# Phase B schedule: layer-norm statistics moved one round earlier, engine orders rearranged, PSUM bank assignment rewritten

A Trainium2 kernel in raw Bass, reviewed for correctness before it was run.

## The reference

~~~python
import numpy as np
import jax
import jax.numpy as jnp
def _softmax(x, axis=-1):
    return jax.nn.softmax(x, axis=axis)
def _gelu(x):
    return jax.nn.gelu(x, approximate=True)
def _silu(x):
    return jax.nn.silu(x)
def _sigmoid(x):
    return jax.nn.sigmoid(x)
def _layernorm(x, axis=-1, eps=1e-05):
    m = jnp.mean(x, axis=axis, keepdims=True)
    v = jnp.var(x, axis=axis, keepdims=True)
    return (x - m) / jnp.sqrt(v + eps)
def _scatter_add(tgt, idx, src, axis=0):
    return tgt.at[idx].add(src)
def _segment_sum(src, seg, n):
    return jax.ops.segment_sum(src, seg, n)
kernel_name = 'mk_cond_resid_d4_seqx_r2_c9856a'
def setup_inputs(seed: int=0):
    np.random.seed(seed)
    _w = jnp.asarray
    def _rec_inputs():
        import jax
        import jax.numpy as jnp
        _rk = jax.random.key(seed)
        x = -0.000125 + 0.9999 * jax.random.normal(jax.random.fold_in(_rk, 1), (4, 1024, 512), jnp.float32)
        _lenS = 1024 - jax.random.randint(jax.random.fold_in(_rk, 7), (4,), 0, max(1, 1024 // 4) + 1, jnp.int32)
        _lenS2 = 1024 - jax.random.randint(jax.random.fold_in(_rk, 8), (4,), 0, max(1, 1024 // 4) + 1, jnp.int32)
        itok_B_0_15 = jax.random.randint(jax.random.fold_in(_rk, 11), (4,), 0, 16, jnp.int32)
        itok_B_0_7 = jax.random.randint(jax.random.fold_in(_rk, 12), (4,), 0, 8, jnp.int32)
        condB_tauraws = -5.74692 + 0.777674 * jax.random.normal(jax.random.fold_in(_rk, 13), (4,), jnp.float32)
        cond_256 = -0.000235209 + 0.019331 * jax.random.normal(jax.random.fold_in(_rk, 14), (4, 128), jnp.float32)
        condB_bn2 = jnp.zeros((4,), jnp.float32)
        cond_1024 = -4.10585e-05 + 0.0199478 * jax.random.normal(jax.random.fold_in(_rk, 16), (4, 512), jnp.float32)
        return (x, itok_B_0_15, itok_B_0_7, condB_tauraws, cond_256, condB_bn2, cond_1024)
    x, itok_B_0_15, itok_B_0_7, condB_tauraws, cond_256, condB_bn2, cond_1024 = _rec_inputs()
    def _L0_cond_setup():
        import jax, jax.numpy as jnp
        import numpy as np
        B, N, DIM = (32, 512, 512)
        HID = 2048
        PART = 128
        OUT = 512
        SHARED = OUT - PART
        E = 16
        key = jax.random.key(seed)
        ks = jax.random.split(key, 8)
        s = 0.02
        return {'x': jax.random.normal(ks[0], (B, N, DIM), dtype=jnp.float32), 'indices': jax.random.randint(ks[1], (B,), 0, E, dtype=jnp.int64), 'fc1_w': jax.random.normal(ks[2], (HID, DIM), dtype=jnp.float32) * s, 'fc1_b': jnp.zeros((HID,), dtype=jnp.float32), 'fc2_w': jax.random.normal(ks[3], (SHARED, HID), dtype=jnp.float32) * s, 'fc2_b': jnp.zeros((SHARED,), dtype=jnp.float32), 'experts_w': jax.random.normal(ks[4], (E, PART, HID), dtype=jnp.float32) * s, 'experts_b': jnp.zeros((E, PART), dtype=jnp.float32)}
    _L0_cond_all = _L0_cond_setup()
    _L0_cond_in = {k: v for k, v in _L0_cond_all.items() if k in ('fc1_w', 'fc1_b', 'fc2_w', 'fc2_b', 'experts_w', 'experts_b')}
    del _L0_cond_all
    def _L1_cond_setup():
        import jax, jax.numpy as jnp
        import numpy as np
        S, O, H = (8, 512, 512)
        B, N = (32, 256)
        key = jax.random.key(seed)
        k1, k2, k3, k4 = jax.random.split(key, 4)
        x = jax.random.normal(k1, (B, N, H), dtype=jnp.float32)
        subject_id = jax.random.randint(k2, (B,), 0, S)
        wbound = jnp.sqrt(2.0 / 6.0) * jnp.sqrt(3.0 / H)
        weight = jax.random.uniform(k3, (S, O, H), minval=-wbound, maxval=wbound, dtype=jnp.float32)
        bbound = 1.0 / jnp.sqrt(H)
        bias = jax.random.uniform(k4, (S, O), minval=-bbound, maxval=bbound, dtype=jnp.float32)
        return {'x': x, 'subject_id': subject_id, 'weight': weight, 'bias': bias}
    _L1_cond_all = _L1_cond_setup()
    _L1_cond_in = {k: v for k, v in _L1_cond_all.items() if k in ('weight', 'bias')}
    del _L1_cond_all
    def _L2_cond_setup():
        import jax, jax.numpy as jnp
        import numpy as np
        import math
        B, T, E, D = (4, 1024, 512, 4)
        def _tau_init(t):
            a = 0.1 ** (1.0 / max(t - 1, 1))
            tt = -math.log(max(a, 1e-10))
            return math.log(math.exp(tt) - 1 + 1e-10)
        def causal_ema(b, tau_raw):
            alpha = jnp.exp(-jax.nn.softplus(tau_raw)).astype(b.dtype)
            def step(h, bt):
                h = alpha * h + bt
                return (h, h)
            h0 = jnp.zeros((b.shape[0], b.shape[2]), b.dtype)
            _, hs = jax.lax.scan(step, h0, jnp.swapaxes(b, 0, 1))
            return jnp.swapaxes(hs, 0, 1)
        key = jax.random.key(seed)
        ks = jax.random.split(key, 10)
        s = 0.02
        return {'x': jax.random.normal(ks[0], (B, T, E), jnp.float32), 'tau_ctx': jnp.float32(_tau_init(max(T // 2, 4))), 'tau_raws': jnp.array([_tau_init(max(T // 2 ** i, 2)) for i in range(D)], jnp.float32), 'Wg': jax.random.normal(ks[1], (E, 2 * E), jnp.float32) * s, 'bg': jnp.full((E,), -0.5, jnp.float32), 'Wn1': jax.random.normal(ks[2], (E // 4, E), jnp.float32) * s, 'bn1': jnp.zeros((E // 4,), jnp.float32), 'Wn2': jax.random.normal(ks[3], (D, E // 4), jnp.float32) * s, 'bn2': jnp.zeros((D,), jnp.float32), 'blend': jax.random.normal(ks[4], (D, E), jnp.float32) * s, 'Wsoma': jax.random.normal(ks[5], (E, E), jnp.float32) * s, 'bsoma': jnp.zeros((E,), jnp.float32), 'Wtemp': jax.random.normal(ks[6], (E, E), jnp.float32) * s, 'btemp': jnp.zeros((E,), jnp.float32), 'Wout': jax.random.normal(ks[7], (E, E), jnp.float32) * s, 'gamma': jnp.ones((E,), jnp.float32), 'beta': jnp.zeros((E,), jnp.float32)}
    _L2_cond_all = _L2_cond_setup()
    _L2_cond_in = {k: v for k, v in _L2_cond_all.items() if k in ('tau_ctx', 'Wg', 'bg', 'Wn1', 'bn1', 'Wsoma', 'bsoma', 'Wtemp', 'btemp', 'Wout', 'gamma', 'beta')}
    del _L2_cond_all
    def _L3_cond_setup():
        import jax, jax.numpy as jnp
        import numpy as np
        INPUT_DIM = 512
        OUTPUT_DIM = 512
        NUM_CATEGORIES = 16
        B, S = (32, 256)
        key = jax.random.key(seed)
        kx, kw, kb, ki = jax.random.split(key, 4)
        k = 1.0 / np.sqrt(INPUT_DIM)
        x = jax.random.normal(kx, (B, S, INPUT_DIM), dtype=jnp.float32)
        weight = jax.random.uniform(kw, (NUM_CATEGORIES, INPUT_DIM, OUTPUT_DIM), dtype=jnp.float32, minval=-k, maxval=k)
        bias = jax.random.uniform(kb, (NUM_CATEGORIES, OUTPUT_DIM), dtype=jnp.float32, minval=-k, maxval=k)
        emb_ids = jax.random.randint(ki, (B,), 0, NUM_CATEGORIES, dtype=jnp.int64)
        return {'x': x, 'emb_ids': emb_ids, 'weight': weight, 'bias': bias}
    _L3_cond_all = _L3_cond_setup()
    _L3_cond_in = {k: v for k, v in _L3_cond_all.items() if k in ('weight', 'bias')}
    del _L3_cond_all
    return {'x': x, 'itok_B_0_15': itok_B_0_15, 'itok_B_0_7': itok_B_0_7, 'condB_tauraws': condB_tauraws, 'cond_256': cond_256, 'condB_bn2': condB_bn2, 'cond_1024': cond_1024, 'L0_cond_fc1_w': _L0_cond_in['fc1_w'], 'L0_cond_fc1_b': _L0_cond_in['fc1_b'], 'L0_cond_fc2_w': _L0_cond_in['fc2_w'], 'L0_cond_fc2_b': _L0_cond_in['fc2_b'], 'L0_cond_experts_w': _L0_cond_in['experts_w'], 'L0_cond_experts_b': _L0_cond_in['experts_b'], 'L1_cond_weight': _L1_cond_in['weight'], 'L1_cond_bias': _L1_cond_in['bias'], 'L2_cond_tau_ctx': _L2_cond_in['tau_ctx'], 'L2_cond_Wg': _L2_cond_in['Wg'], 'L2_cond_bg': _L2_cond_in['bg'], 'L2_cond_Wn1': _L2_cond_in['Wn1'], 'L2_cond_bn1': _L2_cond_in['bn1'], 'L2_cond_Wsoma': _L2_cond_in['Wsoma'], 'L2_cond_bsoma': _L2_cond_in['bsoma'], 'L2_cond_Wtemp': _L2_cond_in['Wtemp'], 'L2_cond_btemp': _L2_cond_in['btemp'], 'L2_cond_Wout': _L2_cond_in['Wout'], 'L2_cond_gamma': _L2_cond_in['gamma'], 'L2_cond_beta': _L2_cond_in['beta'], 'L3_cond_weight': _L3_cond_in['weight'], 'L3_cond_bias': _L3_cond_in['bias']}
def reference(x, itok_B_0_15, itok_B_0_7, condB_tauraws, cond_256, condB_bn2, cond_1024, L0_cond_fc1_w, L0_cond_fc1_b, L0_cond_fc2_w, L0_cond_fc2_b, L0_cond_experts_w, L0_cond_experts_b, L1_cond_weight, L1_cond_bias, L2_cond_tau_ctx, L2_cond_Wg, L2_cond_bg, L2_cond_Wn1, L2_cond_bn1, L2_cond_Wsoma, L2_cond_bsoma, L2_cond_Wtemp, L2_cond_btemp, L2_cond_Wout, L2_cond_gamma, L2_cond_beta, L3_cond_weight, L3_cond_bias):
    import jax
    import jax.numpy as jnp
    def _L0_cond_ref(x, indices, fc1_w, fc1_b, fc2_w, fc2_b, experts_w, experts_b):
        import jax, jax.numpy as jnp
        import numpy as np
        B, N, DIM = (32, 512, 512)
        HID = 2048
        PART = 128
        OUT = 512
        SHARED = OUT - PART
        E = 16
        h = jax.nn.gelu(jnp.einsum('bnd,hd->bnh', x, fc1_w) + fc1_b, approximate=False)
        shared = jnp.einsum('bnh,sh->bns', h, fc2_w) + fc2_b
        We = experts_w[indices]
        be = experts_b[indices]
        expert_x = jnp.einsum('bnh,bph->bnp', h, We) + be[:, None, :]
        return jnp.concatenate([shared, expert_x], axis=-1)
    def _L1_cond_ref(x, subject_id, weight, bias):
        import jax, jax.numpy as jnp
        import numpy as np
        S, O, H = (8, 512, 512)
        B, N = (32, 256)
        W = weight[subject_id]
        b = bias[subject_id]
        y = jnp.einsum('bnh,boh->bno', x, W) + b[:, None, :]
        return y
    def _L2_cond_ref(x, tau_ctx, tau_raws, Wg, bg, Wn1, bn1, Wn2, bn2, blend, Wsoma, bsoma, Wtemp, btemp, Wout, gamma, beta):
        import jax, jax.numpy as jnp
        import numpy as np
        import math
        B, T, E, D = (4, 1024, 512, 4)
        def _tau_init(t):
            a = 0.1 ** (1.0 / max(t - 1, 1))
            tt = -math.log(max(a, 1e-10))
            return math.log(math.exp(tt) - 1 + 1e-10)
        def causal_ema(b, tau_raw):
            alpha = jnp.exp(-jax.nn.softplus(tau_raw)).astype(b.dtype)
            def step(h, bt):
                h = alpha * h + bt
                return (h, h)
            h0 = jnp.zeros((b.shape[0], b.shape[2]), b.dtype)
            _, hs = jax.lax.scan(step, h0, jnp.swapaxes(b, 0, 1))
            return jnp.swapaxes(hs, 0, 1)
        ctx = causal_ema(x, tau_ctx)
        gate_in = jnp.concatenate([x, ctx], axis=-1)
        wg = jax.nn.sigmoid(jnp.einsum('btc,ec->bte', gate_in, Wg) + bg)
        gated = x * wg
        h1 = jax.nn.gelu(jnp.einsum('btc,hc->bth', x, Wn1) + bn1, approximate=False)
        mod = 0.5 + jax.nn.sigmoid(jnp.einsum('bth,dh->btd', h1, Wn2) + bn2)
        traces = jax.vmap(lambda tau, m: causal_ema(gated * m[..., None], tau))(tau_raws, jnp.moveaxis(mod, -1, 0))
        blend_w = jax.nn.softmax(blend, axis=0)
        temporal = jnp.einsum('dbtc,dc->btc', traces, blend_w)
        gate = jax.nn.sigmoid(jnp.einsum('btc,ec->bte', temporal, Wtemp) + btemp)
        soma = jax.nn.gelu(jnp.einsum('btc,ec->bte', x, Wsoma) + bsoma, approximate=False)
        out = jnp.einsum('btc,ec->bte', soma * gate, Wout)
        mu = out.mean(-1, keepdims=True)
        var = out.var(-1, keepdims=True)
        return (out - mu) / jnp.sqrt(var + 1e-05) * gamma + beta
    def _L3_cond_ref(x, emb_ids, weight, bias):
        import jax, jax.numpy as jnp
        import numpy as np
        INPUT_DIM = 512
        OUTPUT_DIM = 512
        NUM_CATEGORIES = 16
        B, S = (32, 256)
        ids = emb_ids.reshape(-1).astype(jnp.int32)
        w = weight[ids]
        b = bias[ids]
        return jnp.einsum('bsi,bij->bsj', x, w) + b[:, None, :]
    x = x + _L0_cond_ref(x, itok_B_0_15, L0_cond_fc1_w, L0_cond_fc1_b, L0_cond_fc2_w, L0_cond_fc2_b, L0_cond_experts_w, L0_cond_experts_b)
    x = x + _L1_cond_ref(x, itok_B_0_7, L1_cond_weight, L1_cond_bias)
    x = x + _L2_cond_ref(x, L2_cond_tau_ctx, condB_tauraws, L2_cond_Wg, L2_cond_bg, L2_cond_Wn1, L2_cond_bn1, cond_256, condB_bn2, cond_1024, L2_cond_Wsoma, L2_cond_bsoma, L2_cond_Wtemp, L2_cond_btemp, L2_cond_Wout, L2_cond_gamma, L2_cond_beta)
    x = x + _L3_cond_ref(x, itok_B_0_15, L3_cond_weight, L3_cond_bias)
    return x
_drawn_inputs = setup_inputs
def setup_inputs(seed=0):
    import zlib
    import numpy as np
    out = dict(_drawn_inputs(seed))
    spreads = {'condB_bn2': (0.0, 2.0),
     'L0_cond_fc1_b': (0.0, 0.1),
     'L0_cond_fc2_b': (0.0, 0.1),
     'L0_cond_experts_b': (0.0, 0.1),
     'L2_cond_bg': (-0.5, 0.6),
     'L2_cond_bn1': (0.0, 2.0),
     'L2_cond_bsoma': (0.0, 0.1),
     'L2_cond_btemp': (0.0, 0.794),
     'L2_cond_gamma': (1.0, 0.2),
     'L2_cond_beta': (0.0, 0.1)}
    factors = {'condB_tauraws': 8.0,
     'cond_256': 8.0,
     'cond_1024': 24.949,
     'L2_cond_Wn1': 8.0,
     'L3_cond_bias': 3.974}
    for name, (base, spread) in spreads.items():
        noise = np.random.default_rng([zlib.crc32(name.encode()), seed]).standard_normal(out[name].shape)
        drawn = base * np.exp(spread * noise) if base else spread * noise
        out[name] = jnp.asarray(drawn.astype(out[name].dtype))
    for name, factor in factors.items():
        out[name] = (out[name] * factor).astype(out[name].dtype)
    return out
~~~

## The kernel before

This version passed the check below.

Parts that the change does not touch are left out, as marked.

~~~python
import numpy as np
import concourse.bass as bass
from concourse import mybir
from contextlib import ExitStack
F32 = mybir.dt.float32
F32R = mybir.dt.float32r
I32 = mybir.dt.int32
ALU = mybir.AluOpType
ACT = mybir.ActivationFunctionType
AX = mybir.AxisListType
P = 128
B, SEQ, DIM = 4, 1024, 512
HID, EXPERTS, SUBJECTS = 2048, 16, 8
TAUS = 4
TOK = 512
HALVES = SEQ // TOK
NT = B * HALVES
KC = DIM // P
HC = HID // P
SH = KC - 1
KIB = 1024
SMALL = dict(fc1_b=HC, fc2_b=KC - 1, taus=1 + TAUS, blend=KC * TAUS, wn2=TAUS, bn1=1, bn2=1, bg=KC, bsoma=KC,
             btemp=KC, gamma=KC, beta=KC)
def build(nc, x, tok16, tok8, small, fc1_w, fc2_w, exp_w, exp_b, l1_w, l1_b, wg, wn1, wsoma, wtemp, wout,
          l3_w, l3_b, out):
    x2_dram = nc.dram_tensor("x2_dram", [NT, P, KC, TOK], F32, kind="Internal").ap()
    mod_dram = nc.dram_tensor("mod_dram", [NT, TAUS, TOK], F32, kind="Internal").ap()
    ctx = ExitStack()
    with ctx:
# ... lines 30 to 38 left out
        def sem(name):
            return ctx.enter_context(nc.semaphore(name))
        NB = KC + SH + 1
        CHUNK_KIB = 2 * NB * P * 4 // KIB
# ... lines 43 to 76 left out
        small_sb = const("small_sb", sum(SMALL.values()))
        at = dict(zip(SMALL, np.cumsum([0] + list(SMALL.values())).tolist()))
        (fc1_b_sb, fc2_b_sb, tau_sb, blend_sb, wn2_sb, bn1_sb, bn2_sb, bg_sb, bsoma_sb, btemp_sb, gamma_sb,
         beta_sb) = [small_sb[:, at[k]:at[k] + n] for k, n in SMALL.items()]
# ... lines 81 to 93 left out
        bank = [ctx.enter_context(nc.psum_tensor(f"bank{i}", [P, TOK], F32)) for i in range(8)]
        acc = bank[0:KC]
        RING_A = bank[KC:8]
# ... lines 97 to 125 left out
        s_pe = {k: sem("s_pe_" + k) for k in
                ("L1", "N1", "SO", "MO", "WG", "TE", "OU", "SS", "RB", "L3")}
        s_x2hi = sem("s_x2hi")
        s_x2lo = sem("s_x2lo")
# ... lines 130 to 170 left out
        UNITS = NT * HC
        CONST_UNIT = HC + 10
        L1_UNIT = 5
        SPLIT_UNIT = HC - KC
        STAGES = []
        def stage_weights(parts, hi, lo, unit, free=None, center=False):
            STAGES.append((parts, hi, lo, unit, free, center))
            return len(STAGES)
        def blocks(n):
            return lambda st: st[:, :].rearrange("p (c n) -> p c n", n=P)[:, n[0]:n[1], :]
# ... lines 181 to 183 left out
        for j in range(HC):
            unit = j - 2 if j >= 2 else -1
            fc1_staged[j] = stage_weights([(blocks((0, KC)), lambda e, s, j=j: fc1_w[j])],
                                          wa[:, j, 0, 0:KC, :], wa[:, j, 1, 0:KC, :], unit)
# ... lines 188 to 192 left out
        for b in range(B):
            if b:
                for q in range(0, HC, KC):
                    t = HALVES * b - 1
                    n = stage_weights([(blocks((0, KC)), lambda e, s, b=b, q=q:
                                        exp_w[bass.ds(e[b], 1), :, q:q + KC, :].rearrange("e p a n -> p (e a) n"))],
                                      wa[:, q:q + KC, 0, NB - 1, :], wa[:, q:q + KC, 1, NB - 1, :],
                                      HC * t + q + KC + 3, (s_fc2, HC * t + q + KC))
                    for j in range(q, q + KC):
                        exp_staged[b, j] = n
            for c in range(KC):
                l1_staged[b] = stage_weights(
                    [(whole, lambda e, s, b=b, c=c: l1_w[bass.ds(s[b], 1), :, c:c + 1, :]
                      .rearrange("e p c n -> p (e c n)"))],
                    l1_hl[:, c, 0, :], l1_hl[:, c, 1, :],
                    HALVES * HC * b + L1_UNIT + KC + c if b else HC - 2 + c,
                    (s_pe["L1"], KC * HALVES * b) if b else None)
        b_staged = {}
        for name, dram, hl, kib, n_in in (("WG", wg, wg_hl, 32, 2 * KC), ("N1", wn1, wn1_hl, 64, 1),
                                          ("SO", wsoma, wsoma_hl, 96, KC), ("TE", wtemp, wtemp_hl, 184, KC),
                                          ("OU", wout, wout_hl, 112, KC)):
            for c in range(n_in):
                chunk = kib // CHUNK_KIB + c // 2
                src = lambda e, s, d=dram, c=c: d[:, c, :]
                if name == "N1":
                    hi, lo = [hl[:, a, :, :].rearrange("p c n -> p (c n)") for a in range(2)]
                    src = lambda e, s, d=dram: d.rearrange("p c n -> p (c n)")
                else:
                    hi, lo = hl[:, c, 0, :], hl[:, c, 1, :]
                unit, free = UNITS - HC + chunk + 3, (s_fc2, UNITS - HC + chunk + 1)
                if name == "TE":
                    free = (s_pe["L1"], KC * NT)
                if name in ("TE", "OU"):
                    unit = UNITS + 2 + (c if name == "TE" else KC + c) // 2
                b_staged[name, c] = stage_weights([(whole, src)], hi, lo, unit, free, center=name == "OU")
            b_staged[name] = b_staged[name, n_in - 1]
        staged_count, loaded = [0, 0], []
        for n, entry in enumerate(STAGES):
            staged_count[n % 2] += 16 * len(entry[0])
            loaded.append((s_st[n % 2], staged_count[n % 2]))
        centered = [n for n, entry in enumerate(STAGES) if entry[5]]
        split_behind = {}
        for n, entry in enumerate(STAGES):
            split_behind.setdefault(entry[3], []).append(n)
        assert [n for u in sorted(split_behind) for n in split_behind[u]] == list(range(len(STAGES)))
        assert max(u for u in split_behind if u < UNITS + 2) == UNITS
        CHUNKS = dict(L1=KC, N1=1, SO=KC, MO=1, WG=KC, TE=KC, OU=KC, SS=1, RB=1, L3=KC)
        LAG = dict(N1=0, MO=0, WG=0, SO=0, TE=1, OU=1, SS=2, RB=2, L3=2)
        READ = dict(L1=s_x2, N1=s_h1, SO=s_soma, MO=s_mod, WG=s_gated, TE=s_spk, SS=s_std, RB=s_z, L3=s_y)
        def chunk_read(k, i, m):
            if k == "fc1":
                return s_hlo, i + 1
            if k == "fc2":
                return s_x1, KC * i + m + 1
            if k == "OU":
                return (s_ssq, SH * i + m) if m else (s_sq, KC * i + 1)
            return READ[k], KC * (i + 1) if k == "RB" else CHUNKS[k] * i + m + 1
        def blended(q):
            n, d = divmod(q, TAUS)
            return (s_blend, (TAUS - 1) * n + d) if d else (s_blend0, n + 1)
        def chunks(k, ms=None):
            return [(k, LAG[k], m) for m in (range(CHUNKS[k]) if ms is None else ms)]
        def four(k, lag):
            return [(k, lag, m) for m in range(KC)]
        def rounds(steps, behind, first, last=None):
            had = set(first).union(*behind.values())
            order = list(first)
            for r in range(1, NT + 2):
                order += [(k, r - lag, m) for k, lag, m in (last if last and r == NT + 1 else steps)
                          if 0 <= r - lag < NT and (k, r - lag, m) not in had]
            return order
        LAST = NT - 1
        PE_A = {UNITS - 4: [("N1", 0, 0)], UNITS - 3: [("MO", 0, 0)]}
        for m in range(KC):
            PE_A[UNITS - 2 + m] = [("WG", 0, m)]
        PE_ORDER = rounds(
            chunks("N1") + [("WX", 0, 0)] + chunks("MO") + chunks("TE", [0]) + chunks("SS") + chunks("TE", [1]) +
            chunks("RB") + chunks("TE", [2, 3]) + [("WX", 0, 1), ("WX", 0, 2)] + chunks("WG") + chunks("OU") +
            chunks("L3") + chunks("SO"),
            PE_A, four("L1", LAST) + chunks("SO"))
        ACT_A = {UNITS - 5: [("X2H", 0, 0), ("X2H", 0, 1)],
                 UNITS - 4: [("X2H", 0, 2), ("X2H", 0, 3), ("CTXH", 0, 0), ("CTXH", 0, 1)],
                 UNITS - 3: [("N1", 0, 0), ("CTXH", 0, 2), ("CTXH", 0, 3)],
                 UNITS - 2: [("MO", 0, 0)],
                 UNITS - 1: [("WG", 0, 0), ("BL", 0, 0)],
                 UNITS: [("WG", 0, 1), ("BL", 0, 1), ("WG", 0, 2)] + four("X1H", LAST) + [("WG", 0, 3)]}
        ACT_ORDER = rounds(
            chunks("N1") + chunks("MO") + chunks("TE", [0]) + chunks("SS") + chunks("TE", [1, 2, 3]) +
            four("CTXH", 0) + four("SPKH", 1) + [("WG", 0, 0), ("BL", 0, 0)] + four("W3H", 2) +
            [("WG", 0, 1), ("WG", 0, 2), ("BL", 0, 1), ("WG", 0, 3)] + four("X3H", 2) +
            [("OU", 1, 0), ("BL", 0, 2), ("OU", 1, 1), ("OU", 1, 2), ("OU", 1, 3), ("BL", 0, 3),
             ("TEMPH", 0, 0), ("TEMPH", 0, 1), ("TEMPH", 0, 2), ("SO", 0, 0), ("TEMPH", 0, 3)] +
            chunks("SO", [1, 2, 3]) + four("X2H", -1),
            ACT_A,
            [("BL", 0, 2), ("ST TE", 0, 0), ("ST TE", 0, 1), ("SO", 0, 0), ("BL", 0, 3)] + chunks("SO", [1, 2, 3]) + [("ST TE", 0, 2), ("ST TE", 0, 3)] +
            four("X2H", 1) + four("TEMPH", 0) + [("N1", 1, 0)] + four("CTXH", 1) +
            [("MO", 1, 0), ("ST OU", 0, 0), ("ST OU", 0, 1)] + four("TE", 0) + [("ST OU", 0, 2), ("ST OU", 0, 3)])
        V_A = {UNITS - 5: [("X2L", 0, 0), ("X2L", 0, 1)],
               UNITS - 4: [("X2L", 0, 2), ("X2L", 0, 3), ("CTX", 0, 0)],
               UNITS - 3: [("CTX", 0, 1)],
               UNITS - 1: [("WG", 0, 0)],
               UNITS: [("WG", 0, 1)] + four("X1", LAST) + four("X1L", LAST)}
        V_ORDER = rounds(
            [("SS", 2, 0), ("SPK", 1, 0), ("SPK", 1, 1), ("Z", 2, 0), ("Z", 2, 1), ("X3", 2, 0), ("Z", 2, 2),
             ("X3", 2, 1), ("Z", 2, 3), ("X3", 2, 2), ("X3", 2, 3), ("SPK", 1, 2), ("SPK", 1, 3),
             ("CTX", 0, 0), ("CTX", 0, 1)] + four("SPKL", 1) + [("WG", 0, 0)] + four("W3L", 2) +
            [("WG", 0, 1)] + four("X3L", 2) + [("WG", 0, 2), ("OU", 1, 0), ("WG a", 0, 3), ("L3", 2, 0),
             ("L3", 2, 1), ("WG b", 0, 3), ("L3", 2, 2), ("WG c", 0, 3), ("L3", 2, 3)] +
            four("TEMPL", 0) + four("X2L", -1),
            V_A,
            [("WG", 0, 2)] + four("L1", LAST) + [("ST TE", 0, 0), ("ST TE", 0, 1), ("WG a", 0, 3),
             ("WG b", 0, 3), ("WG c", 0, 3), ("ST TE", 0, 2),
             ("ST TE", 0, 3)] + four("X2L", 1) + four("TEMPL", 0) + [("CTX", 1, 0), ("CTX", 1, 1),
             ("ST OU", 0, 0), ("ST OU", 0, 1)] + four("SPK", 0) + [("ST OU", 0, 2), ("ST OU", 0, 3)],
            [("SS", 2, 0), ("Z", 2, 0), ("Z", 2, 1), ("X3", 2, 0), ("Z", 2, 2), ("X3", 2, 1), ("X3L", 2, 0),
             ("Z", 2, 3), ("X3", 2, 2), ("X3L", 2, 1), ("X3", 2, 3), ("X3L", 2, 2), ("X3L", 2, 3)] +
            four("L3", 2))
        bank_of, before, holder = {}, {}, [None] * 8
        def take(key, n):
            bank_of[key], before[key], holder[n] = bank[n], holder[n], key
        ring = []
        for u in range(UNITS + 2):
            t, j = divmod(u, HC)
            if u < UNITS:
                ring.append(("fc1", u, 0))
            if 0 < t < NT and L1_UNIT <= j < L1_UNIT + KC:
                ring.append(("L1", t - 1, j - L1_UNIT))
            ring += PE_A.get(u, [])
        for n, key in enumerate(ring):
            take(key, KC + n % KC)
        for n in range(KC):
            holder[n] = ("fc2", NT - 1, n)
        in_turn = list(range(KC)) + [KC + (len(ring) + q) % KC for q in range(KC)]
        turn, begun = 0, set()
        for k, i, m in PE_ORDER:
            key = ("WG" if k == "WX" else k, i, m)
            if key in bank_of:
                begun.discard(key)
                continue
            while holder[in_turn[turn % 8]] in begun:
                turn += 1
            take(key, in_turn[turn % 8])
            turn += 1
            if k == "WX":
                begun.add(key)
        block = ctx.enter_context(nc.Block())
        @block.sync
        def _(eng):
            wait = Waits(eng)
            def load_part(n, part):
                columns_of, source = STAGES[n][0][part]
                eng.dma_start(columns_of(stage[n % 2]), source(expert, subject)).then_inc(s_st[n % 2], 16)
            def load_stage(n):
                wait(s_stlo, n - 1)
                for part in range(len(STAGES[n][0])):
                    load_part(n, part)
            expert = subject = None
            eng.dma_start(idx[0:1, 0:B], tok16).then_inc(s_idx, 16)
            eng.dma_start(idx[0:1, B:2 * B], tok8).then_inc(s_idx, 16)
            load_part(0, 0)
            for c in range(KC):
                eng.dma_start(x_raw[0][:, c, :], x[0, :, c, :]).then_inc(s_x0[c], 16)
            load_part(1, 0)
            wait(s_idx, 32)
            expert = [nc.sync.value_load(idx[0:1, b:b + 1], min_val=0, max_val=EXPERTS - 1) for b in range(B)]
            subject = [nc.sync.value_load(idx[0:1, B + b:B + b + 1], min_val=0, max_val=SUBJECTS - 1)
                       for b in range(B)]
            load_part(1, 1)
            def load_x(t):
                if t >= 2:
                    wait(s_x2st, 16 * (t - 1))
                eng.dma_start(x_raw[t % 2][:, :, :], x[t]).then_inc(s_xld[t % 2], 16)
            def store_x2(t):
                wait(s_x2, KC * (t + 1))
                eng.dma_start(x2_dram[t], x_raw[t % 2][:, :, :]).then_inc(s_x2st, 16)
            def load_xt_part(i, c):
                eng.dma_start(xt[i % 3][:, c, :], x2_dram[i, :, c, :]).then_inc(s_xt[i % 3], 16)
            def load_xt(i):
                if i == 0:
                    wait(s_x2st, 16 * (NT - 1))
                elif i == 1:
                    wait(s_pe["L1"], KC * NT)
                else:
                    wait(s_x2st, 16 * NT)
                for c in range(KC):
                    load_xt_part(i, c)
            def load_l3w(b):
                if b:
                    wait(s_pe["L3"], KC * HALVES * b)
                else:
                    wait(s_fc2, UNITS - HC + 2)
                eng.dma_start(l3w_raw[:, :, 1, :], l3_w[bass.ds(expert[b], 1), :, :, :]
                              .rearrange("e p c n -> p (e c) n")).then_inc(s_l3w, 16)
            transfers = [(STAGES[n - 2][3], lambda n=n: load_stage(n)) for n in range(2, len(STAGES))]
            transfers.append((3, lambda: load_x(1)))
            for t in range(NT - 1):
                done = HC * (t + 1) + L1_UNIT + KC
                transfers.append((done, lambda t=t: store_x2(t)))
                if t + 2 < NT:
                    transfers.append((done + 0.5, lambda t=t: load_x(t + 2)))
            transfers.append((UNITS - HC + L1_UNIT + KC + 0.5, lambda: load_xt(0)))
            transfers.append((UNITS - HC + L1_UNIT + KC + 0.6, lambda: load_l3w(0)))
            transfers.append((UNITS + 1, lambda: load_xt(1)))
            transfers.append((UNITS + 1.5, lambda: store_x2(NT - 1)))
            transfers.append((UNITS + 2.5, lambda: load_xt(2)))
            for _, transfer in sorted(transfers, key=lambda v: v[0]):
                transfer()
            for r in range(NT + 2):
                i = r - LAG["L3"]
                if i < 0:
                    continue
                if i % HALVES == HALVES - 1 and i + 1 < NT:
                    load_l3w((i + 1) // HALVES)
                for c in range(KC):
                    wait(s_y, KC * i + c + 1)
                    eng.dma_start(out[i, :, c, :], xt[i % 3][:, c, :]).then_inc(s_out[c], 16)
                    if c and i + 3 < NT:
                        wait(s_out[c - 1], 16 * (i + 1))
                        load_xt_part(i + 3, c - 1)
# ... lines 412 to 418 left out
        def _(eng):
# ... lines 420 to 438 left out
            for i in range(NT):
# ... lines 440 to 442 left out
                if i:
                    wait(s_drive, KC * TAUS * i)
                else:
                    wait(s_fc2, UNITS - HC + 10)
                eng.dma_start(mod_t[:, :, :], mod_dram[i:i + 1, :, :].to_broadcast([P, TAUS, TOK])
                              ).then_inc(s_mld, 16)
        @block.scalar
        def _(eng):
            wait = Waits(eng)
            def stage_hi(n):
                parts, hi, _, _, free, center = STAGES[n]
                wait(*loaded[n])
                if center:
                    wait(s_cen, 3 * (centered.index(n) + 1))
                if free:
                    wait(*free)
                src = stage[n % 2][:, :]
                if len(hi.shape) == 3:
                    src = src.rearrange("p (c n) -> p c n", n=P)
                eng.activation(hi, src, ACT.Copy).then_inc(s_sthi, 1)
            def x_hi(t, c):
                if t:
                    wait(s_xld[t % 2], 16 * ((t + 1) // 2))
                else:
                    wait(s_x0[c], 16)
                if t >= 2:
                    wait(s_pe["L1"], KC * (t - 1))
                eng.activation(x_hl[t % 2][:, 0, c, :], x_raw[t % 2][:, c, :], ACT.Copy).then_inc(s_xhi, 1)
            def x1_hi(t, c):
# ... lines 472 to 474 left out
            def x2_hi(i, c):
                wait(s_xt[i % 3], 16 * KC * (i // 3 + 1))
                if i:
                    wait(s_pe["SO"], KC * i)
                else:
                    wait(s_fc2, UNITS - HC + 4)
                eng.activation(x2_hl[:, 0, c, :], xt[i % 3][:, c, :], ACT.Copy).then_inc(s_x2hi, 1)
            def step(k, i, m):
                if k == "X2H":
                    return x2_hi(i, m)
                if k == "X1H":
                    return x1_hi(i, m)
                if k[:2] == "ST":
                    return stage_hi(b_staged[k[3:], m] - 1)
                n = CHUNKS.get(k, KC) * i + m
                if k in CHUNKS:
                    ps = bank_of[k, i, m]
                    wait(s_pe[k], n + 1)
                if k == "SS":
                    if i:
                        wait(s_rstd, i)
                    eng.activation(std[:, :], ps[:, 0:TOK // P], ACT.Sqrt, bias=eps_sb[:, 0:1],
                                   scale=1.0 / DIM).then_inc(s_std, 1)
                elif k == "CTXH":
                    wait(s_ctx, n + 1)
                    if i:
                        wait(s_pe["WG"], KC * i)
                    else:
                        wait(s_pe["L1"], KC * (NT - 1))
                    if i >= 2:
                        wait(s_x3, KC * (i - 1))
                    eng.activation(ctx_hi[:, m, :], ctx_raw[:, m, :], ACT.Copy).then_inc(s_ctxhi, 1)
                elif k == "N1":
                    if i:
                        wait(s_mst, 16 * i)
                    else:
                        wait(s_fc2, UNITS - HC + 9)
                    if i > 2:
                        wait(s_pe["L3"], KC * (i - 2))
                    eng.activation(h1[:, :], ps[:, :], ACT.Gelu, bias=bn1_sb[:, 0:1]).then_inc(s_h1, 1)
                elif k == "MO":
                    eng.activation(mod_row[0:TAUS, :], ps[0:TAUS, :], ACT.Tanh, bias=bn2_sb[0:TAUS, 0:1],
                                   scale=0.5).then_inc(s_mod, 1)
                elif k == "WG":
                    eng.activation(ps[:, :], ps[:, :], ACT.Tanh, bias=bg_sb[:, m:m + 1],
                                   scale=0.5).then_inc(s_wgt, 1)
                elif k == "TEMPH":
                    wait(s_x2st, 16 * NT)
                    wait(*blended(TAUS * n + TAUS - 1))
                    if i:
                        wait(s_pe["OU"], KC * i)
                    eng.activation(ts_hi[:, m, :], temporal[:, m, :], ACT.Copy).then_inc(s_temphi, 1)
                elif k == "TE":
                    eng.activation(ps[:, :], ps[:, :], ACT.Tanh, bias=btemp_sb[:, m:m + 1],
                                   scale=0.5).then_inc(s_gate, 1)
                elif k == "SPKH":
                    wait(s_spk, n + 1)
                    wait(s_pe["TE"], KC * (i + 1))
                    eng.activation(ts_hi[:, m, :], soma[:, m, :], ACT.Copy).then_inc(s_spkhi, 1)
                elif k == "SO":
                    if i:
                        wait(s_pe["OU"], KC * i)
                    eng.activation(soma[:, m, :], ps[:, :], ACT.Gelu,
                                   bias=bsoma_sb[:, m:m + 1]).then_inc(s_soma, 1)
                elif k == "OU":
                    wait(s_pe["WG"], KC * min(i + 2, NT))
                    eng.activation(o_sb[:, m, :], ps[:, :], ACT.Copy).then_inc(s_o, 1)
                    wait(s_o, n + 1)
                    if m == 0 and i:
                        wait(s_pe["SS"], i)
                    eng.activation(sumsq[:, :] if m == 0 else ps[:, :], ps[:, :], ACT.Square).then_inc(s_sq, 1)
                elif k == "BL":
                    wait(s_trace, TAUS * n + 1)
                    if i:
                        wait(s_pe["TE"], KC * i)
                    eng.activation(temporal[:, m, :], drive[TAUS * n % 2][:, :], ACT.Identity,
                                   scale=blend_sb[:, TAUS * m:TAUS * m + 1]).then_inc(s_blend0, 1)
                elif k == "W3H":
                    if i % HALVES == 0:
                        wait(s_l3w, 16 * (i // HALVES + 1))
                        eng.activation(l3w_hl[:, m, 0, :], l3w_raw[:, m, 1, :], ACT.Copy).then_inc(s_w3hi, 1)
                elif k == "X3H":
                    wait(s_x3, n + 1)
                    wait(s_pe["WG"], KC * min(i + 3, NT))
                    if i:
                        wait(s_pe["L3"], KC * i)
                    eng.activation(x3_hi[m][:, :], xt[i % 3][:, m, :], ACT.Copy).then_inc(s_x3hi, 1)
            stage_hi(0)
# ... lines 563 to 567 left out
            for u in range(UNITS + 1):
                t, j = divmod(u, HC)
                if u < UNITS:
# ... lines 571 to 576 left out
                    eng.activation(h_hl[u % 2][:, 0, :], ps[:, :], ACT.Copy).then_inc(s_hhi, 1)
                if t and t < NT and j in (2, 3):
                    x1_hi(t - 1, 2 * (j - 2))
                    x1_hi(t - 1, 2 * (j - 2) + 1)
# ... lines 581 to 584 left out
                if u == CONST_UNIT:
                    eng.activation(alpha[:, :], tau_sb, ACT.Exp).then_inc(s_exp, 1)
                    wait(s_cst, 2)
                    eng.activation(blend_sb, blend_sb, ACT.Exp).then_inc(s_exp, 1)
                if j >= SPLIT_UNIT and t + 1 < NT:
                    x_hi(t + 1, j - SPLIT_UNIT)
            for behind in ACT_ORDER:
                step(*behind)
        @block.tensor
        def _(eng):
            wait = Waits(eng)
            def split_product(ps, w_hi, w_lo, x_hi, x_lo, first, last):
                eng.matmul(ps, w_hi, x_hi, start=first, stop=False)
                eng.matmul(ps, w_hi, x_lo, start=False, stop=False)
                return eng.matmul(ps, w_lo, x_hi, start=False, stop=last)
            def bank_free(key):
                if before[key]:
                    wait(*chunk_read(*before[key]))
            def fc1(u):
                t, j = divmod(u, HC)
# ... lines 605 to 611 left out
            def fc2(u):
                t, j = divmod(u, HC)
                wait(s_hlo, u + 1)
                b = t // HALVES
                wait(s_stlo, exp_staged[b, j] if b else fc2_staged[j])
                if j == 0 and t:
                    wait(s_x1, KC * t)
                for m in range(KC):
# ... lines 620 to 622 left out
            def l1(t, m):
                bank_free(("L1", t, m))
                ps = bank_of["L1", t, m]
                wait(s_stlo, l1_staged[t // HALVES])
                wait(s_x1lo, KC * (t + 1))
                for c in range(KC):
                    mm = split_product(ps[:, :], l1_hl[:, c, 0, m * P:(m + 1) * P],
                                       l1_hl[:, c, 1, m * P:(m + 1) * P], x_hl[t % 2][:, 0, c, :],
                                       x_hl[t % 2][:, 1, c, :], c == 0, c == KC - 1)
                mm.then_inc(s_pe["L1"], 1)
            def split_terms(k, i, m, cs):
                n_in = 2 * KC if k == "WG" else KC
                for c in cs:
                    if k == "N1":
                        w_hi, w_lo = wn1_hl[:, 0, c, :], wn1_hl[:, 1, c, :]
                    else:
                        w_hl = dict(WG=wg_hl, SO=wsoma_hl, TE=wtemp_hl, OU=wout_hl, L3=l3w_hl)[k]
                        w_hi, w_lo = w_hl[:, c, 0, m * P:(m + 1) * P], w_hl[:, c, 1, m * P:(m + 1) * P]
                    if k == "TE":
                        wait(s_templo, KC * i + c + 1)
                        v_hi, v_lo = ts_hi[:, c, :], temporal_lo[:, c, :]
                    elif k == "OU":
                        wait(s_spklo, KC * i + c + 1)
                        v_hi, v_lo = ts_hi[:, c, :], spikes_lo[:, c, :]
                    elif k == "L3":
                        wait(s_x3lo, KC * i + c + 1)
                        v_hi, v_lo = x3_hi[c][:, :], x3_lo[c][:, :]
                    elif c >= KC:
                        wait(s_ctxlo, KC * i + c - KC + 1)
                        v_hi, v_lo = ctx_hi[:, c - KC, :], ctx_lo[:, c - KC, :]
                    else:
                        wait(s_x2lo, KC * i + c + 1)
                        v_hi, v_lo = x2_hl[:, 0, c, :], x2_hl[:, 1, c, :]
# ... lines 656 to 658 left out
            def step(k, i, m):
                b = i // HALVES
                if k == "WX":
                    wait(s_stlo, b_staged["WG"])
                    bank_free(("WG", i, m))
                    split_terms("WG", i, m, range(KC))
                    return
                ps = bank_of[k, i, m]
                if k == "WG" and ("WX", i, m) in PE_ORDER:
                    split_terms(k, i, m, range(KC, 2 * KC)).then_inc(s_pe[k], 1)
                    return
                if k == "L3":
                    wait(s_w3lo, KC * (b + 1))
                if k == "L3" and i == NT - 1:
                    if m == 0:
                        for a in range(KC):
# ... lines 675 to 680 left out
                    return
                if k == "L1":
                    l1(i, m)
                    return
                bank_free((k, i, m))
                if k in b_staged:
                    wait(s_stlo, b_staged[k])
                    split_terms(k, i, m, range(2 * KC if k == "WG" else KC)).then_inc(s_pe[k], 1)
                elif k == "MO":
                    wait(s_h1, i + 1)
                    eng.matmul(ps[0:TAUS, :], wn2_sb, h1[:, :], start=True, stop=True).then_inc(s_pe[k], 1)
                elif k == "SS":
                    wait(s_cst, 1)
                    wait(s_ssq, SH * (i + 1))
# ... lines 695 to 697 left out
                    mm.then_inc(s_pe[k], 1)
                elif k == "RB":
                    for q in range(TOK // P):
                        wait(s_diag, (TOK // P) * i + q + 1)
                        mm = eng.matmul(ps[:, q * P:(q + 1) * P], ones[:, :], diag[:, q, :],
                                        start=True, stop=True)
                    mm.then_inc(s_pe[k], 1)
                elif k == "L3":
                    split_terms(k, i, m, range(KC)).then_inc(s_pe[k], 1)
            for u in range(UNITS + 2):
# ... lines 708 to 710 left out
                if u >= 2:
                    fc2(u - 2)
                if 0 < t < NT and L1_UNIT <= j < L1_UNIT + KC:
                    l1(t - 1, j - L1_UNIT)
                for behind in PE_A.get(u, []):
# ... lines 716 to 719 left out
        def _(eng):
# ... lines 721 to 723 left out
            def stage_lo(n):
                _, hi, lo, _, _, center = STAGES[n]
                st = stage[n % 2]
                if center:
                    q = 3 * centered.index(n)
                    wait(*loaded[n])
                    eng.tensor_reduce(wout_mean[:, :], st[:, :], AX.X, ALU.add).then_inc(s_cen, 1)
                    wait(s_cen, q + 1)
                    eng.tensor_scalar(wout_mean[:, :], wout_mean[:, :], 1.0 / DIM, None, ALU.mult
# ... lines 733 to 737 left out
                src = st[:, :]
                if len(lo.shape) == 3:
                    src = src.rearrange("p (c n) -> p c n", n=P)
                wait(s_sthi, n + 1)
# ... lines 742 to 750 left out
            def x1_of(t, m):
                wait(s_fc2, HC * (t + 1))
                bias = fc2_b_sb[:, m:m + 1] if m < SH else exp_b_sb[:, t // HALVES:t // HALVES + 1]
                xr = x_raw[t % 2][:, m, :]
                eng.scalar_tensor_tensor(xr, acc[m][:, :], bias, xr, ALU.add, ALU.add).then_inc(s_x1, 1)
            def x2_of(t, m):
                ps = bank_of["L1", t, m]
                wait(s_pe["L1"], KC * t + m + 1)
                b = t // HALVES
                xr = x_raw[t % 2][:, m, :]
# ... lines 761 to 789 left out
            def step(k, i, m):
# ... lines 791 to 804 left out
                elif k == "SS":
# ... lines 806 to 809 left out
                    if i:
                        wait(s_pe["L3"], KC * i)
                    for q in range(TOK // P):
                        eng.tensor_scalar(diag[:, q, :], ident[:, :], rstd[:, q:q + 1], None, ALU.mult
                                          ).then_inc(s_diag, 1)
                elif k == "Z":
                    wait(s_pe["RB"], i + 1)
                    wait(s_o, n + 1)
                    eng.scalar_tensor_tensor(o_sb[:, m, :], o_sb[:, m, :], gamma_sb[:, m:m + 1],
                                             bank_of["RB", i, 0][:, :], ALU.mult, ALU.mult).then_inc(s_z, 1)
                elif k == "X3":
                    wait(s_z, n + 1)
                    eng.scalar_tensor_tensor(xi[:, m, :], o_sb[:, m, :], beta_sb[:, m:m + 1], xi[:, m, :],
                                             ALU.add, ALU.add).then_inc(s_x3, 1)
                elif k == "X3L":
                    wait(s_x3hi, n + 1)
# ... lines 826 to 832 left out
                elif k == "CTX":
                    def context_of(c):
# ... lines 835 to 838 left out
                        eng.tensor_tensor_scan(ctx_raw[:, c, :], alpha[:, 0:1].to_broadcast([P, TOK]),
                                               xi[:, c, :], start, ALU.mult, ALU.add).then_inc(s_ctx, 1)
                    def keep_last(c):
                        if first_half:
# ... lines 843 to 851 left out
                    else:
                        wait(s_pe["L1"], KC * (NT - 1))
                    if i > 2:
                        wait(s_pe["L3"], KC * (i - 2))
                    for half in (context_of, keep_last, context_lo):
                        half(2 * m)
                        half(2 * m + 1)
                elif k == "SPK":
                    wait(s_gate, n + 1)
                    wait(s_soma, n + 1)
                    eng.scalar_tensor_tensor(soma[:, m, :], bank_of["TE", i, m][:, :], 1.0, soma[:, m, :],
                                             ALU.add, ALU.mult).then_inc(s_spk, 1)
                elif k == "SPKL":
                    wait(s_spkhi, n + 1)
                    low_part(spikes_lo[:, m, :], soma[:, m, :], ts_hi[:, m, :]).then_inc(s_spklo, 1)
                elif k[:2] == "WG":
                    c = m
                    def gated_of():
# ... lines 870 to 874 left out
                        eng.scalar_tensor_tensor(gated[:, :], bank_of["WG", i, c][:, :], 1.0, xi[:, c, :],
                                                 ALU.add, ALU.mult).then_inc(s_gated, 1)
                        wait(s_gated, n + 1)
                        wait(s_mld, 16 * (i + 1))
                    def drive_of(d):
# ... lines 880 to 884 left out
                        eng.scalar_tensor_tensor(drive[q % 2][:, :], mod_t[:, d, :], 2.0, gated[:, :],
                                                 ALU.add, ALU.mult).then_inc(s_drive, 1)
                    def trace_of(d):
                        q = TAUS * n + d
# ... lines 889 to 896 left out
                    def blend_of(d):
# ... lines 898 to 903 left out
                        if d:
                            wait(*blended(q - 1))
                            eng.scalar_tensor_tensor(te, tr[:, :], blend_sb[:, TAUS * c + d:TAUS * c + d + 1],
                                                     te, ALU.mult, ALU.add).then_inc(s_blend, 1)
                    if k in ("WG", "WG a"):
                        gated_of()
# ... lines 910 to 935 left out
                elif k == "L3":
                    wait(s_pe["L3"], n + 1)
                    eng.scalar_tensor_tensor(xi[:, m, :], bank_of[k, i, m][:, :],
                                             l3_b_sb[:, b * KC + m:b * KC + m + 1], xi[:, m, :],
                                             ALU.add, ALU.add).then_inc(s_y, 1)
            eng.memset(ones[:, :], 1.0)
            eng.memset(eps_sb[:, :], 1e-5).then_inc(s_cst, 1)
# ... lines 943 to 976 left out
def kernel(x, itok_B_0_15, itok_B_0_7, condB_tauraws, cond_256, condB_bn2, cond_1024, L0_cond_fc1_w,
# ... lines 978 to 1025 left out
    for name, v in data.items():
        arrays["in_" + name] = np.ascontiguousarray(v)
        args.append(nc.dram_tensor("in_" + name, v.shape, mybir.dt.from_np(v.dtype), kind="ExternalInput").ap())
    args.append(nc.dram_tensor("out", [NT, P, KC, TOK], F32, kind="ExternalOutput").ap())
# ... lines 1030 to 1034 left out
~~~

## The change

The change computes the layer-norm statistics (SS) and their broadcast (RB) in the same round as the OU product they belong to, rather than one round later. The normalisation can then open the next Vector round without waiting for a Tensor, Scalar, Vector, Tensor chain. The Scalar and Vector orders are rearranged to fit: the context work comes before the spikes, and the split gated chunk becomes chunk 2 instead of chunk 3. Bank assignment becomes a least-recently-used queue that keeps L3, SS, SO and RB off the bank whose gate chunk is read late.

~~~diff
--- before.py
+++ after.py
@@ -236,9 +236,9 @@
             split_behind.setdefault(entry[3], []).append(n)
         assert [n for u in sorted(split_behind) for n in split_behind[u]] == list(range(len(STAGES)))
         assert max(u for u in split_behind if u < UNITS + 2) == UNITS
         CHUNKS = dict(L1=KC, N1=1, SO=KC, MO=1, WG=KC, TE=KC, OU=KC, SS=1, RB=1, L3=KC)
-        LAG = dict(N1=0, MO=0, WG=0, SO=0, TE=1, OU=1, SS=2, RB=2, L3=2)
+        LAG = dict(N1=0, MO=0, WG=0, SO=0, TE=1, OU=1, SS=1, RB=1, L3=2)
         READ = dict(L1=s_x2, N1=s_h1, SO=s_soma, MO=s_mod, WG=s_gated, TE=s_spk, SS=s_std, RB=s_z, L3=s_y)
         def chunk_read(k, i, m):
             if k == "fc1":
                 return s_hlo, i + 1
@@ -265,25 +265,25 @@
         PE_A = {UNITS - 4: [("N1", 0, 0)], UNITS - 3: [("MO", 0, 0)]}
         for m in range(KC):
             PE_A[UNITS - 2 + m] = [("WG", 0, m)]
         PE_ORDER = rounds(
-            chunks("N1") + [("WX", 0, 0)] + chunks("MO") + chunks("TE", [0]) + chunks("SS") + chunks("TE", [1]) +
-            chunks("RB") + chunks("TE", [2, 3]) + [("WX", 0, 1), ("WX", 0, 2)] + chunks("WG") + chunks("OU") +
-            chunks("L3") + chunks("SO"),
+            chunks("N1") + [("WX", 0, 0)] + chunks("MO") + chunks("TE") + [("WX", 0, 1), ("WX", 0, 2)] +
+            chunks("WG") + chunks("OU") + chunks("L3") + chunks("SS") + chunks("SO", [0, 1, 2]) + chunks("RB") +
+            chunks("SO", [3]),
             PE_A, four("L1", LAST) + chunks("SO"))
         ACT_A = {UNITS - 5: [("X2H", 0, 0), ("X2H", 0, 1)],
                  UNITS - 4: [("X2H", 0, 2), ("X2H", 0, 3), ("CTXH", 0, 0), ("CTXH", 0, 1)],
                  UNITS - 3: [("N1", 0, 0), ("CTXH", 0, 2), ("CTXH", 0, 3)],
                  UNITS - 2: [("MO", 0, 0)],
                  UNITS - 1: [("WG", 0, 0), ("BL", 0, 0)],
                  UNITS: [("WG", 0, 1), ("BL", 0, 1), ("WG", 0, 2)] + four("X1H", LAST) + [("WG", 0, 3)]}
         ACT_ORDER = rounds(
-            chunks("N1") + chunks("MO") + chunks("TE", [0]) + chunks("SS") + chunks("TE", [1, 2, 3]) +
-            four("CTXH", 0) + four("SPKH", 1) + [("WG", 0, 0), ("BL", 0, 0)] + four("W3H", 2) +
-            [("WG", 0, 1), ("WG", 0, 2), ("BL", 0, 1), ("WG", 0, 3)] + four("X3H", 2) +
-            [("OU", 1, 0), ("BL", 0, 2), ("OU", 1, 1), ("OU", 1, 2), ("OU", 1, 3), ("BL", 0, 3),
-             ("TEMPH", 0, 0), ("TEMPH", 0, 1), ("TEMPH", 0, 2), ("SO", 0, 0), ("TEMPH", 0, 3)] +
-            chunks("SO", [1, 2, 3]) + four("X2H", -1),
+            chunks("N1") + chunks("MO") + [("CTXH", 0, 0), ("CTXH", 0, 1), ("TE", 1, 0), ("CTXH", 0, 2),
+             ("CTXH", 0, 3)] + chunks("TE", [1, 2, 3]) + four("SPKH", 1) + [("WG", 0, 0), ("BL", 0, 0)] +
+            four("W3H", 2) + [("WG", 0, 1), ("WG", 0, 2), ("BL", 0, 1), ("WG", 0, 3)] + four("X3H", 2) +
+            chunks("OU") + [("BL", 0, 2)] + chunks("SS") + [("SO", 0, 0), ("SO", 0, 1), ("TEMPH", 0, 0),
+             ("TEMPH", 0, 1), ("SO", 0, 2), ("SO", 0, 3), ("BL", 0, 3), ("TEMPH", 0, 2)] + four("X2H", -1) +
+            [("TEMPH", 0, 3)],
             ACT_A,
             [("BL", 0, 2), ("ST TE", 0, 0), ("ST TE", 0, 1), ("SO", 0, 0), ("BL", 0, 3)] + chunks("SO", [1, 2, 3]) + [("ST TE", 0, 2), ("ST TE", 0, 3)] +
             four("X2H", 1) + four("TEMPH", 0) + [("N1", 1, 0)] + four("CTXH", 1) +
             [("MO", 1, 0), ("ST OU", 0, 0), ("ST OU", 0, 1)] + four("TE", 0) + [("ST OU", 0, 2), ("ST OU", 0, 3)])
@@ -292,20 +292,18 @@
                UNITS - 3: [("CTX", 0, 1)],
                UNITS - 1: [("WG", 0, 0)],
                UNITS: [("WG", 0, 1)] + four("X1", LAST) + four("X1L", LAST)}
         V_ORDER = rounds(
-            [("SS", 2, 0), ("SPK", 1, 0), ("SPK", 1, 1), ("Z", 2, 0), ("Z", 2, 1), ("X3", 2, 0), ("Z", 2, 2),
-             ("X3", 2, 1), ("Z", 2, 3), ("X3", 2, 2), ("X3", 2, 3), ("SPK", 1, 2), ("SPK", 1, 3),
-             ("CTX", 0, 0), ("CTX", 0, 1)] + four("SPKL", 1) + [("WG", 0, 0)] + four("W3L", 2) +
-            [("WG", 0, 1)] + four("X3L", 2) + [("WG", 0, 2), ("OU", 1, 0), ("WG a", 0, 3), ("L3", 2, 0),
-             ("L3", 2, 1), ("WG b", 0, 3), ("L3", 2, 2), ("WG c", 0, 3), ("L3", 2, 3)] +
-            four("TEMPL", 0) + four("X2L", -1),
+            [("Z", 2, 0), ("Z", 2, 1), ("X3", 2, 0), ("Z", 2, 2), ("X3", 2, 1), ("Z", 2, 3), ("X3", 2, 2),
+             ("X3", 2, 3), ("CTX", 0, 0), ("CTX", 0, 1)] + four("SPK", 1) + four("SPKL", 1) + [("WG", 0, 0)] +
+            four("W3L", 2) + [("WG", 0, 1)] + four("X3L", 2) + [("OU", 1, 0), ("WG a", 0, 2)] + four("L3", 2) +
+            [("SS", 1, 0), ("WG b", 0, 2), ("WG c", 0, 2), ("WG", 0, 3)] + four("TEMPL", 0) + four("X2L", -1),
             V_A,
-            [("WG", 0, 2)] + four("L1", LAST) + [("ST TE", 0, 0), ("ST TE", 0, 1), ("WG a", 0, 3),
-             ("WG b", 0, 3), ("WG c", 0, 3), ("ST TE", 0, 2),
+            [("WG a", 0, 2), ("WG b", 0, 2), ("WG c", 0, 2)] + four("L1", LAST) +
+            [("ST TE", 0, 0), ("ST TE", 0, 1), ("WG", 0, 3), ("ST TE", 0, 2),
              ("ST TE", 0, 3)] + four("X2L", 1) + four("TEMPL", 0) + [("CTX", 1, 0), ("CTX", 1, 1),
              ("ST OU", 0, 0), ("ST OU", 0, 1)] + four("SPK", 0) + [("ST OU", 0, 2), ("ST OU", 0, 3)],
-            [("SS", 2, 0), ("Z", 2, 0), ("Z", 2, 1), ("X3", 2, 0), ("Z", 2, 2), ("X3", 2, 1), ("X3L", 2, 0),
+            [("Z", 2, 0), ("Z", 2, 1), ("X3", 2, 0), ("Z", 2, 2), ("X3", 2, 1), ("X3L", 2, 0),
              ("Z", 2, 3), ("X3", 2, 2), ("X3L", 2, 1), ("X3", 2, 3), ("X3L", 2, 2), ("X3L", 2, 3)] +
             four("L3", 2))
         bank_of, before, holder = {}, {}, [None] * 8
         def take(key, n):
@@ -321,21 +319,24 @@
         for n, key in enumerate(ring):
             take(key, KC + n % KC)
         for n in range(KC):
             holder[n] = ("fc2", NT - 1, n)
-        in_turn = list(range(KC)) + [KC + (len(ring) + q) % KC for q in range(KC)]
-        turn, begun = 0, set()
+        waiting = list(range(KC)) + [KC + (len(ring) + q) % KC for q in range(KC)]
+        begun = set()
         for k, i, m in PE_ORDER:
             key = ("WG" if k == "WX" else k, i, m)
             if key in bank_of:
                 begun.discard(key)
-                continue
-            while holder[in_turn[turn % 8]] in begun:
-                turn += 1
-            take(key, in_turn[turn % 8])
-            turn += 1
-            if k == "WX":
-                begun.add(key)
+                n = holder.index(key)
+            else:
+                late = [n for n in waiting if holder[n] in begun or
+                        k in ("L3", "SS", "SO", "RB") and holder[n][0] == "WG" and holder[n][2] == KC - 1]
+                n = next(n for n in waiting if n not in late)
+                take(key, n)
+                if k == "WX":
+                    begun.add(key)
+            waiting.remove(n)
+            waiting.append(n)
         block = ctx.enter_context(nc.Block())
         @block.sync
         def _(eng):
             wait = Waits(eng)
~~~

## The check

The check is the build for the chip, then a run in the instruction-level simulator with its race detector on. The run must end, and the outputs must be finite and agree with the reference within bounds. The ways it can end:

A. it passes
B. a data race: two accesses to the same memory (SBUF, PSUM or DRAM) that nothing orders, a PSUM bank conflict among them
C. a semaphore race: a wait that different increments can meet, or an increment or clear that is not ordered with a wait and can change what the wait sees
D. deadlock or hang: instructions wait on each other for ever, whether the build finds the cycle, the simulator stops, or the run times out
E. NaN or inf turns up in an output or on the way
F. wrong values: finite, but they differ from the reference by more than the check allows
G. a read of memory that was never written or still holds another tile's data, or an access out of bounds
H. the build refuses the kernel: no space, an operand or instruction that the hardware rules do not allow, or a check of the builder such as low-precision accumulation
I. the chip stops the program with an error

## The review, before the run

The risks, in order, are a wait cycle between the three in-order engines, a PSUM bank retaken too early, and a buffer whose lifetime moved.

**Bank assignment.** The ring has 128 + 28 + 6 = 162 entries, so `waiting` starts as [0,1,2,3,6,7,4,5].
- L1(7,0..3) take banks 0–3. SO(0,0..2) take 6, 7, 4. SO(0,3) skips bank 5 (WG(0,3)) and takes 0, waiting for `s_x2` 29.
- In round 2, N1 takes WG(1,3)'s bank, MO takes SS(0)'s, and TE(1,3) takes RB(0)'s with `s_z` 4.
- Later in round 2, L3(0,0..2) take WG(2,0..2), L3(0,3) takes OU(1,0), and SS(1) takes OU(1,1). SO(2,0) and SO(2,1) take OU(1,2) and OU(1,3). SO(2,2), RB(1) and SO(2,3) take L3(0,0..2).
- Round 3 repeats the pattern.
- In the tail, L3(7,0..3) get four distinct banks, held by OU(7,2), OU(7,3), L3(6,0) and L3(6,1). The special last-tile L3 path needs that.
- Each new key records its holder in `before`, and `chunk_read` names the last reader: `s_z` KC*(i+1) for RB, `s_std` for SS, `s_ssq` or `s_sq` for OU. A begun WX bank stays in `begun`, so it is not retaken and `holder.index(key)` finds it.

**Wait cycles.** In Vector round r the order is OU(r-1), `WG a`(r,2), L3(r-2), SS(r-1), `WG b`, `WG c`, WG(r,3).
- PE L3(r-2,2) needs `s_gated` of `WG a`, which precedes V L3.
- PE SS(r-1) needs V OU, also earlier.
- SO(r,2), RB(r-1) and SO(r,3) need `s_y` from V L3, which comes before V SS.
- RB needs `s_diag` from V SS. BL(r,3) follows SO(r,3) on Scalar, and V WG(r,3) follows SS. No cycle closes.
- The `late` rule is necessary: WG(r,3) is read only after V SS, so SS or RB waiting on that bank would lock.
- CTXH(r) waits for X3(r-2), which now opens the Vector round. TE(r-1,3) waits for Z(r-2), which needs only RB(r-2) from the previous round.

**Least trusted place.** Scalar runs BL(r,2) before SS(r-1), and BL waits for `s_trace` TAUS*n+1. Vector reaches `WG b` only after its SS, which needs Scalar's SS. The first trace must therefore lie in `WG a`. That body is not shown beyond `gated_of()`. With two `drive` buffers and BL filling the gap before the third drive, the first trace belongs there.

**Statistics buffers.**
- `sumsq` is rewritten only after `wait(s_pe["SS"], i)`, and its lifetime is now shorter.
- `std` is guarded by `wait(s_rstd, i)`.
- `diag`(i) waits for L3(i-1), which now precedes SS(i) on PE and follows RB(i-1). If `diag` shares storage with an x3 buffer, that wait still covers it, and X3H(i) comes only after Z(i) has seen RB(i). For i=0 there is no L3 wait, but `s_std` already implies that PE has finished WG(1).
- `rstd` is rewritten after Z(i-1) has waited for RB(i-1).
- `o_sb` appears to share space with `ctx_hi`. CTXH still waits for `s_x3` KC*(i-1), and OU still waits for WG(i+1).

**Counts and order.**
- SS(7) and RB(7) fall in round 8, so dropping SS from the last Vector list is right.
- WG, BL, SO, TEMPH and X2H all stay in ascending chunk order on each engine, so thresholds such as `TAUS * n + 1` keep their meaning.
- `x2_hl` is still rewritten only after `s_pe["SO"]` KC*i, although SO(r,3) now follows RB.
- X2H(r+1) placed before TEMPH(r,3) needs only SO(r) and the tile load released by L3(r-2). Both come earlier.
- CTX before SPK already occurred for tile 1 in the opening list, which argues against a clash there.

**Numerics, shapes and operands.** No instruction's arithmetic, dtype or access pattern changes. RB and SS still write whole regions before they are read.

Chances: A 86%, B 4%, C 1%, D 6%, E 0.5%, F 1%, G 0.5%, H 0.5%, I 0.5%.
Forecast: A

## The result

The version passed the check.

## An earlier try

An earlier version of this change deadlocked:

~~~text
DeadlockException: Deadlock detected!
simulate(): machine quiescent with 35 timeline(s) still parked — deadlock:
  core 0 I-10451: parked on SemWait { wait: SyncWait { sync_type: semaphore, id: 145, ant_name: Some("s_pe_L3"), wait_mode: sem_ge_imm, wait_value: Some(4), wait_reg: None }, receive_overhead_ns: 7 }
  core 0 I-10453: parked on DeviceAcquire { device: Engine { engine: DVE, component: WAIT_STAGE }, role: OTHER, parts: DeviceParts { mask: 65535, mode: 0 } }
  core 0 I-10455: parked on DeviceAcquire { device: Engine { engine: DVE, component: WAIT_STAGE }, role: OTHER, parts: DeviceParts { mask: 65535, mode: 0 } }
  core 0 I-10456: parked on DeviceAcquire { device: Engine { engine: DVE, component: WAIT_STAGE }, role: OTHER, parts: DeviceParts { mask: 65535, mode: 0 } }
  core 0 I-10457: parked on DeviceAcquire { device: Engine { engine: DVE, component: WAIT_STAGE }, role: OTHER, parts: DeviceParts { mask: 65535, mode: 0 } }
  core 0 I-10458: parked on DeviceAcquire { device: Engine { engine: DVE, component: WAIT_STAGE }, role: OTHER, parts: DeviceParts { mask: 65535, mode: 0 } }
[cut]
~~~

From that version to this one:

~~~diff
--- before.py
+++ after.py
@@ -314,31 +314,34 @@
             if u < UNITS:
                 ring.append(("fc1", u, 0))
             if 0 < t < NT and L1_UNIT <= j < L1_UNIT + KC:
                 ring.append(("L1", t - 1, j - L1_UNIT))
             ring += PE_A.get(u, [])
         for n, key in enumerate(ring):
             take(key, KC + n % KC)
         for n in range(KC):
             holder[n] = ("fc2", NT - 1, n)
-        in_turn = list(range(KC)) + [KC + (len(ring) + q) % KC for q in range(KC)]
-        turn, begun = 0, set()
+        waiting = list(range(KC)) + [KC + (len(ring) + q) % KC for q in range(KC)]
+        begun = set()
         for k, i, m in PE_ORDER:
             key = ("WG" if k == "WX" else k, i, m)
             if key in bank_of:
                 begun.discard(key)
-                continue
-            while holder[in_turn[turn % 8]] in begun:
-                turn += 1
-            take(key, in_turn[turn % 8])
-            turn += 1
-            if k == "WX":
-                begun.add(key)
+                n = holder.index(key)
+            else:
+                late = [n for n in waiting if holder[n] in begun or
+                        k in ("L3", "SS", "SO", "RB") and holder[n][0] == "WG" and holder[n][2] == KC - 1]
+                n = next(n for n in waiting if n not in late)
+                take(key, n)
+                if k == "WX":
+                    begun.add(key)
+            waiting.remove(n)
+            waiting.append(n)
         block = ctx.enter_context(nc.Block())
         @block.sync
         def _(eng):
             wait = Waits(eng)
             def load_part(n, part):
                 columns_of, source = STAGES[n][0][part]
                 eng.dma_start(columns_of(stage[n % 2]), source(expert, subject)).then_inc(s_st[n % 2], 16)
             def load_stage(n):
                 wait(s_stlo, n - 1)
~~~

## Which parts matter

Each of these was run through the same check:

- the change without its part at lines 240 to 240 (from `LAG = dict(N1=0, MO=0, WG=0, SO=0, TE=1, OU=1, SS=2, RB=2, L3=2)`) of the kernel before: deadlocked ("DeadlockException: Deadlock detected! / simulate(): machine quiescent with 13 timeline(s) still parked — deadlock: /   core 0 I-10229: parked on SemWait { wait: SyncWait { sync_type: semaphore, id: 173, ant_name: Some("s_std"), wait_mode: sem_ge_imm, wait_value: Some(1), wait_reg: None }, receive_overhead_ns: 7 }")

## Why

The change holds because no engine is asked to wait for something queued behind its own wait. The new bank rule is one of the parts that make that true; the lag table is another.

**The bank of the last gate chunk.** Late in Vector round 2 the order is OU(1,0), `WG a`(2,2), L3(0,0..3), SS(1), `WG b`, `WG c`, WG(2,3). So V L3(0,3) stands before V WG(2,3), and only the latter brings `s_gated` to 4*2+3+1 = 12.

The earlier try differs from this version only in the bank loop. Its rotation starts at [0,1,2,3,6,7,4,5] and counts out as follows.
- Round 1 starts at turn 8 and ends at turn 28.
- In round 2, WX(2,0) takes bank 7.
- WG(2,3), at turn 37, also takes bank 7.
- L3(0,0..2) take banks 2, 3 and 6, and L3(0,3), at turn 45, takes bank 7.

Tensor L3(0,3) then waits in `bank_free` for `s_gated` 12. V L3(0,3) waits in `wait(s_pe["L3"], n + 1)` with n+1 = 4, and WG(2,3) is behind it. The tool's first parked instruction, on `s_pe_L3` with `wait_value: Some(4)`, fits this. In the lines printed it is the first Vector wait for 4 on that semaphore.

In the version that passed, round 2 gives WG(2,3) bank 1. After L3(0,0..2) have taken banks 4, 7 and 2, bank 1 heads `waiting`, and this test skips it: `k in ("L3", "SS", "SO", "RB") and holder[n][0] == "WG" and holder[n][2] == KC - 1`. L3(0,3) takes bank 0, last held by OU(1,0), whose `s_sq` wait depends on nothing behind V L3. Dropping "L3" from the tuple would bring the same cycle back (not run). Dropping only "SS" is also not run.

**The lag table and the order lists must agree.** Vector names ("SS",1,0) by hand, while Tensor and Scalar take SS from `LAG` through `chunks("SS")`. With SS and RB left at 2, V SS(0) stands in round 1 but Scalar SS(0) moves to round 2. Before it, Scalar has BL(1,3), which waits for `s_trace` 4*7+1 = 29. That comes from V WG(1,3), behind V SS(0). The run without the LAG part deadlocked on `s_std` at 1. The line does not name the engine, and the Vector wait is in lines left out, but this cycle fits.

**BL(r,2) before SS(r-1) on Scalar.** V SS stands between `WG a` and `WG b`. If the first trace of chunk 2 were in `WG b`, Scalar BL would wait for Vector, and Vector SS for Scalar. The trace code is not printed; the run ended, so the trace cannot be behind V SS.

**Buffers.**
- `diag`: V SS(i) waits for `s_pe["L3"]` at KC*i. On Tensor, L3(i-1) follows RB(i-1), the last reader of the old `diag`.
- `o_sb`: Scalar X3H(i-1), with `wait(s_x3, n + 1)`, precedes OU(i), so Z and X3 of the earlier tile are done before the overwrite.
- `sumsq` and `std` keep `wait(s_pe["SS"], i)` and `wait(s_rstd, i)`.

**Not settled.** Storage shared between buffers is in lines left out, so those aliases rest on the race detector's pass. No time is shown, so nothing says whether the new schedule is faster.

## On a chip

No chip run is shown. The Trainium skill's PSUM page says that two engines on one bank and quadrant at once raise an error and can return wrong data, so correct use of the reassigned banks on a chip rests on the waits in `chunk_read`, on the readers' waits for `s_pe` and, where Vector reads a bank after Scalar, on Vector's waits for Scalar's step (`s_wgt`, `s_gate`, `s_sq`), which the simulator's race detector accepted. Whether the chip's activation tables give Sqrt, Tanh and Gelu as close to the reference as the simulator does is not shown.

## The review in hindsight

The forecast was right. The deciding step was to run the allocator by hand: "L3(0,3) takes OU(1,0)" says that L3 steps over the bank of WG(2,3), and the earlier try deadlocked where the old rotation gave L3(0,3) that very bank. Placing V L3 and V SS ahead of WG(r,3) in the Vector order was the other half. The place of least trust, BL(r,2) before SS(r-1), was well chosen, and the pass settles it.

One sentence is loose: "so SS or RB waiting on that bank would lock." The lock seen was L3's. On the lines shown RB would only be delayed: V SS needs Scalar SS and Tensor SS, both ahead of RB, and the gated step of WG(r,3) needs nothing from RB. The earlier rotation also put SO(1,2) on the bank of WG(1,3), and that run still got to L3 in round 2. So, on the lines shown, L3 and SS are the kinds that close a cycle (SS was not run); for SO and RB the rule avoids a delay.

The review did not say what happens if the lag table and the hand-written Vector list disagree; the run without the LAG part shows one such case that hangs.

## What to carry to other kernels

When in-order engines are rescheduled, treat each reuse of a PSUM bank as a wait edge and recount the allocator with real numbers. A rotation that was safe under the old order can hand a bank to a step whose reader stands ahead of the bank's last reader. Where one engine's order comes from a lag table and another's is written by hand, check that both place the same step in the same round.
